# Final attention and expert loop: pairwise ordering of Gelu and Exp, earlier hidden products and gating, and a separate release semaphore for the expert sum

A Trainium2 kernel in raw Bass, reviewed for correctness before it was run.

## The reference

~~~python
import numpy as np
import jax
import jax.numpy as jnp
def _softmax(x, axis=-1):
    return jax.nn.softmax(x, axis=axis)
def _gelu(x):
    return jax.nn.gelu(x, approximate=True)
def _silu(x):
    return jax.nn.silu(x)
def _sigmoid(x):
    return jax.nn.sigmoid(x)
def _layernorm(x, axis=-1, eps=1e-05):
    m = jnp.mean(x, axis=axis, keepdims=True)
    v = jnp.var(x, axis=axis, keepdims=True)
    return (x - m) / jnp.sqrt(v + eps)
def _scatter_add(tgt, idx, src, axis=0):
    return tgt.at[idx].add(src)
def _segment_sum(src, seg, n):
    return jax.ops.segment_sum(src, seg, n)
kernel_name = 'mk_recurrent_d2_jaxref_r8_e3ce61'
def setup_inputs(seed: int=0):
    np.random.seed(seed)
    _w = jnp.asarray
    def _L0_attn_setup():
        import jax, jax.numpy as jnp
        import numpy as np
        key = jax.random.key(seed)
        k1, k2, k3, k4, k5 = jax.random.split(key, 5)
        B, L, D = (4, 512, 128)
        return {'x': jax.random.normal(k1, (B, L, D), dtype=jnp.float32), 'phazor': jax.random.normal(k2, (D, 2), dtype=jnp.float32), 'phazor_init': jax.random.normal(k3, (D, 2), dtype=jnp.float32), 'last_conv_re': jax.random.normal(k4, (D,), dtype=jnp.float32), 'last_conv_im': jax.random.normal(k5, (D,), dtype=jnp.float32)}
    _L0_attn_in = _L0_attn_setup()
    def _L0_ffn_setup():
        import jax, jax.numpy as jnp
        import numpy as np
        H = 128
        E = 32
        TOP_K = 4
        I = 96
        I_SH = 256
        SCALE = 0.02
        key = jax.random.key(seed)
        ks = jax.random.split(key, 9)
        inp = {'hidden_states': jax.random.normal(ks[0], (2, 64, H), dtype=jnp.float32), 'router_w': jax.random.normal(ks[1], (H, E), dtype=jnp.float32) * SCALE, 'w_gate': jax.random.normal(ks[2], (E, H, I), dtype=jnp.float32) * SCALE, 'w_up': jax.random.normal(ks[3], (E, H, I), dtype=jnp.float32) * SCALE, 'w_down': jax.random.normal(ks[4], (E, I, H), dtype=jnp.float32) * SCALE, 'sh_gate': jax.random.normal(ks[5], (H, I_SH), dtype=jnp.float32) * SCALE, 'sh_up': jax.random.normal(ks[6], (H, I_SH), dtype=jnp.float32) * SCALE, 'sh_down': jax.random.normal(ks[7], (I_SH, H), dtype=jnp.float32) * SCALE, 'sh_gate_w': jax.random.normal(ks[8], (H, 1), dtype=jnp.float32) * SCALE}
        return inp
    _L0_ffn_in = _L0_ffn_setup()
    def _L1_attn_setup():
        import jax, jax.numpy as jnp
        import numpy as np
        DIM = 128
        B, S = (4, 512)
        key = jax.random.key(seed)
        ks = jax.random.split(key, 7)
        s = 1.0 / np.sqrt(DIM)
        return {'x': jax.random.normal(ks[0], (B, S, DIM), dtype=jnp.float32), 'wq': jax.random.uniform(ks[1], (DIM, DIM), minval=-s, maxval=s, dtype=jnp.float32), 'bq': jax.random.uniform(ks[2], (DIM,), minval=-s, maxval=s, dtype=jnp.float32), 'wk': jax.random.uniform(ks[3], (DIM, DIM), minval=-s, maxval=s, dtype=jnp.float32), 'bk': jax.random.uniform(ks[4], (DIM,), minval=-s, maxval=s, dtype=jnp.float32), 'wv': jax.random.uniform(ks[5], (DIM, DIM), minval=-s, maxval=s, dtype=jnp.float32), 'bv': jax.random.uniform(ks[6], (DIM,), minval=-s, maxval=s, dtype=jnp.float32)}
    _L1_attn_in = _L1_attn_setup()
    def _L1_ffn_setup():
        import jax, jax.numpy as jnp
        import numpy as np
        E = 8
        TOP_K = 2
        H = 128
        I = 64
        B, S = (2, 256)
        def _moe_forward(hidden_states, w_gate, w_fc, w_proj):
            b, s, h = hidden_states.shape
            x = hidden_states.reshape(-1, h)
            T = x.shape[0]
            router_logits = x @ w_gate.T
            topk_vals, topk_idx = jax.lax.top_k(router_logits, TOP_K)
            router_weights = jax.nn.softmax(topk_vals.astype(jnp.float32), axis=-1).astype(x.dtype)
            gates = jnp.zeros((T, E), x.dtype).at[jnp.arange(T)[:, None], topk_idx].add(router_weights)
            hmid = jax.nn.gelu(jnp.einsum('th,eih->tei', x, w_fc), approximate=False)
            y = jnp.einsum('tei,ehi->teh', hmid, w_proj)
            out = jnp.einsum('teh,te->th', y, gates)
            return out.reshape(b, s, h)
        key = jax.random.key(seed)
        k0, k1, k2, k3 = jax.random.split(key, 4)
        std = 0.02
        return {'hidden_states': jax.random.normal(k0, (B, S, H), dtype=jnp.float32), 'w_gate': jax.random.normal(k1, (E, H), dtype=jnp.float32) * std, 'w_fc': jax.random.normal(k2, (E, I, H), dtype=jnp.float32) * std, 'w_proj': jax.random.normal(k3, (E, H, I), dtype=jnp.float32) * (std / np.sqrt(48.0))}
    _L1_ffn_in = _L1_ffn_setup()
    _d = {'L0_attn_x': _L0_attn_in['x'], 'L0_attn_phazor': _L0_attn_in['phazor'], 'L0_attn_phazor_init': _L0_attn_in['phazor_init'], 'L0_attn_last_conv_re': _L0_attn_in['last_conv_re'], 'L0_attn_last_conv_im': _L0_attn_in['last_conv_im'], 'L0_ffn_router_w': _L0_ffn_in['router_w'], 'L0_ffn_w_gate': _L0_ffn_in['w_gate'], 'L0_ffn_w_up': _L0_ffn_in['w_up'], 'L0_ffn_w_down': _L0_ffn_in['w_down'], 'L0_ffn_sh_gate': _L0_ffn_in['sh_gate'], 'L0_ffn_sh_up': _L0_ffn_in['sh_up'], 'L0_ffn_sh_down': _L0_ffn_in['sh_down'], 'L0_ffn_sh_gate_w': _L0_ffn_in['sh_gate_w'], 'L1_attn_wq': _L1_attn_in['wq'], 'L1_attn_bq': _L1_attn_in['bq'], 'L1_attn_wk': _L1_attn_in['wk'], 'L1_attn_bk': _L1_attn_in['bk'], 'L1_attn_wv': _L1_attn_in['wv'], 'L1_attn_bv': _L1_attn_in['bv'], 'L1_ffn_w_gate': _L1_ffn_in['w_gate'], 'L1_ffn_w_fc': _L1_ffn_in['w_fc'], 'L1_ffn_w_proj': _L1_ffn_in['w_proj']}
    _x0 = _d['L0_attn_x']
    _d['L0_attn_x'] = jax.random.normal(jax.random.fold_in(jax.random.key(seed), 1), (16, 256, 128), dtype=_x0.dtype)
    del _x0
    return _d
def reference(L0_attn_x, L0_attn_phazor, L0_attn_phazor_init, L0_attn_last_conv_re, L0_attn_last_conv_im, L0_ffn_router_w, L0_ffn_w_gate, L0_ffn_w_up, L0_ffn_w_down, L0_ffn_sh_gate, L0_ffn_sh_up, L0_ffn_sh_down, L0_ffn_sh_gate_w, L1_attn_wq, L1_attn_bq, L1_attn_wk, L1_attn_bk, L1_attn_wv, L1_attn_bv, L1_ffn_w_gate, L1_ffn_w_fc, L1_ffn_w_proj):
    def _L0_attn_ref(x, phazor, phazor_init, last_conv_re, last_conv_im):
        import jax, jax.numpy as jnp
        import numpy as np
        B, L, D = x.shape
        in_dtype = x.dtype
        x = x.astype(jnp.float32)
        ph = jax.lax.complex(phazor[:, 0], phazor[:, 1])
        ph_init = jax.lax.complex(phazor_init[:, 0], phazor_init[:, 1])
        last_conv = jax.lax.complex(last_conv_re, last_conv_im)
        mag = jnp.abs(ph)
        ph = ph / mag * jnp.exp(-mag)
        t = jnp.arange(L)[:, None]
        prog = ph[None, :] ** t
        filt = prog * ph_init[None, :]
        filt_fft = jnp.fft.fft(filt, n=2 * L, axis=0)
        x_fft = jnp.fft.fft(x, n=2 * L, axis=1)
        conv = jnp.fft.ifft(filt_fft[None, :, :] * x_fft, axis=1)[:, :L, :]
        conv_with_past = conv + last_conv[None, None, :] * prog[None, :, :] * ph[None, None, :]
        return conv_with_past.real.astype(in_dtype)
    def _L0_ffn_ref(hidden_states, router_w, w_gate, w_up, w_down, sh_gate, sh_up, sh_down, sh_gate_w):
        import jax, jax.numpy as jnp
        import numpy as np
        H = 128
        E = 32
        TOP_K = 4
        I = 96
        I_SH = 256
        SCALE = 0.02
        orig_shape = hidden_states.shape
        x = hidden_states.reshape(-1, H)
        logits = x @ router_w
        probs = jax.nn.softmax(logits, axis=-1)
        topk_w, topk_idx = jax.lax.top_k(probs, TOP_K)
        topk_w = topk_w / jnp.sum(topk_w, axis=-1, keepdims=True)
        combine = jnp.sum(jax.nn.one_hot(topk_idx, E, dtype=x.dtype) * topk_w[..., None], axis=1)
        g = jnp.einsum('th,ehi->tei', x, w_gate)
        u = jnp.einsum('th,ehi->tei', x, w_up)
        act = jax.nn.silu(g) * u
        eo = jnp.einsum('tei,eih->teh', act, w_down)
        routed = jnp.einsum('te,teh->th', combine, eo)
        sh = jax.nn.silu(x @ sh_gate) * (x @ sh_up) @ sh_down
        sh = sh * jax.nn.sigmoid(x @ sh_gate_w)
        return (routed + sh).reshape(orig_shape)
    def _L1_attn_ref(x, wq, bq, wk, bk, wv, bv):
        import jax, jax.numpy as jnp
        import numpy as np
        DIM = 128
        B, S = (4, 512)
        scale = x.shape[-1] ** (-0.5)
        q = x @ wq.T + bq
        k = x @ wk.T + bk
        v = x @ wv.T + bv
        scores = jnp.einsum('bqd,bkd->bqk', q, k) * scale
        attn = jax.nn.softmax(scores, axis=-1)
        return jnp.einsum('bqk,bkd->bqd', attn, v)
    def _L1_ffn_ref(hidden_states, w_gate, w_fc, w_proj):
        import jax, jax.numpy as jnp
        import numpy as np
        E = 8
        TOP_K = 2
        H = 128
        I = 64
        B, S = (2, 256)
        def _moe_forward(hidden_states, w_gate, w_fc, w_proj):
            b, s, h = hidden_states.shape
            x = hidden_states.reshape(-1, h)
            T = x.shape[0]
            router_logits = x @ w_gate.T
            topk_vals, topk_idx = jax.lax.top_k(router_logits, TOP_K)
            router_weights = jax.nn.softmax(topk_vals.astype(jnp.float32), axis=-1).astype(x.dtype)
            gates = jnp.zeros((T, E), x.dtype).at[jnp.arange(T)[:, None], topk_idx].add(router_weights)
            hmid = jax.nn.gelu(jnp.einsum('th,eih->tei', x, w_fc), approximate=False)
            y = jnp.einsum('tei,ehi->teh', hmid, w_proj)
            out = jnp.einsum('teh,te->th', y, gates)
            return out.reshape(b, s, h)
        return _moe_forward(hidden_states, w_gate, w_proj=w_proj, w_fc=w_fc)
    x = L0_attn_x
    xn = _layernorm(x, axis=-1)
    s = _L0_attn_ref(xn, L0_attn_phazor, L0_attn_phazor_init, L0_attn_last_conv_re, L0_attn_last_conv_im)
    g = _silu(_L0_ffn_ref(xn, L0_ffn_router_w, L0_ffn_w_gate, L0_ffn_w_up, L0_ffn_w_down, L0_ffn_sh_gate, L0_ffn_sh_up, L0_ffn_sh_down, L0_ffn_sh_gate_w))
    x = x + s * g
    xn = _layernorm(x, axis=-1)
    s = _L1_attn_ref(xn, L1_attn_wq, L1_attn_bq, L1_attn_wk, L1_attn_bk, L1_attn_wv, L1_attn_bv)
    g = _silu(_L1_ffn_ref(xn, L1_ffn_w_gate, L1_ffn_w_fc, L1_ffn_w_proj))
    x = x + s * g
    return x
_drawn_inputs = setup_inputs
def setup_inputs(seed=0):
    import zlib
    import numpy as np
    out = dict(_drawn_inputs(seed))
    spreads = {}
    factors = {'L0_attn_phazor': 8.0,
     'L0_attn_phazor_init': 8.0,
     'L0_attn_last_conv_re': 64.0,
     'L0_attn_last_conv_im': 64.0,
     'L0_ffn_router_w': 8.0,
     'L0_ffn_w_gate': 8.0,
     'L0_ffn_w_up': 8.0,
     'L0_ffn_w_down': 8.0,
     'L0_ffn_sh_gate': 8.0,
     'L0_ffn_sh_up': 8.0,
     'L0_ffn_sh_down': 8.0,
     'L0_ffn_sh_gate_w': 8.0,
     'L1_attn_wq': 26.516,
     'L1_attn_bq': 64.0,
     'L1_attn_wk': 26.343,
     'L1_attn_wv': 26.65,
     'L1_attn_bv': 64.0,
     'L1_ffn_w_gate': 28.404,
     'L1_ffn_w_fc': 29.662,
     'L1_ffn_w_proj': 26.127,
     'L1_attn_bk': 8.0}
    for name, (base, spread) in spreads.items():
        noise = np.random.default_rng([zlib.crc32(name.encode()), seed]).standard_normal(out[name].shape)
        drawn = base * np.exp(spread * noise) if base else spread * noise
        out[name] = jnp.asarray(drawn.astype(out[name].dtype))
    for name, factor in factors.items():
        out[name] = (out[name] * factor).astype(out[name].dtype)
    return out
~~~

## The kernel before

This version passed the check below.

Parts that the change does not touch are left out, as marked.

~~~python
from contextlib import ExitStack
import concourse.bass as bass
from concourse import mybir
ALU = mybir.AluOpType
ACT = mybir.ActivationFunctionType
AX = mybir.AxisListType
F32 = mybir.dt.float32
BF16 = mybir.dt.bfloat16
I32 = mybir.dt.int32
U32 = mybir.dt.uint32
P = 128
SEQ = 256
NSEQ = 16
NT = NSEQ * SEQ // P
GT = 4
NG = NT // GT
GW = GT * P
E0, I0, TOP0 = 32, 96, 4
ISH = 256
E1, I1 = 8, 64
CH1 = E1 * I1 // P
NH = 2
HT = NT // NH
ST = -(-(HT * P * TOP0 + E0 * (P - 1)) // P // GT) * GT
SG = ST // GT
FSEQ = NSEQ // 2
VW = P + 1
NORM_AT = {2: 3, 4: 4, 6: 5, 8: 6, 10: 7}
BATCHES = ((0, 2), (2, 1), (3, 1), (4, 1), (5, 1), (6, 1), (7, 1))
BT = 8
EARLY = 2
EPS = 1e-5
FIRST = 2
SCALE = float(P) ** -0.5
# ... lines 35 to 56 left out
def summed(b):
    for ahead in (2, 1):
        if b > 0 and turned(b + ahead) is not None:
            return 2 * turned(b + ahead) + 2 - ahead
    return None
# ... lines 62 to 82 left out
def build(nc, x, phazor, phazor_init, last_re, last_im, router_w, w_gate, w_up, w_down, sh_gate, sh_up,
          sh_down, sh_gate_w, wq, bq, wk, bk, wv, bv, w_gate1, w_fc, w_proj, out):
    slot_rows = [nc.dram_tensor(f"slot_rows{r}", [ST * P, P], F32, kind="Internal").ap() for r in range(NH)]
    expert_rows = [nc.dram_tensor(f"expert_rows{r}", [ST * P, P], F32, kind="Internal").ap() for r in range(NH)]
# ... lines 87 to 91 left out
    with ctx:
        def sb(name, shape, dt=F32):
            return ctx.enter_context(nc.sbuf_tensor(name, shape, dt))
        def sem(name):
            return ctx.enter_context(nc.semaphore(name))
# ... lines 97 to 173 left out
        gath = [buf[:, u * 2 * TOP0 * P:(u + 1) * 2 * TOP0 * P].rearrange("p (n d) -> p n d", d=P)
                for buf in (onehot[:].rearrange("p n e -> p (n e)"), route_tmp[:].rearrange("p a n -> p (a n)"))
                for u in range(2)]
        hg = [rows_4[:, 2 * u:2 * u + 2, :].rearrange("p a (b n) -> p (a b) n", n=SEQ) for u in range(2)]
        s_rec = tab_tmp
        xn1 = rec[:].rearrange("p c (a d) -> p (c a) d", d=P)
# ... lines 180 to 198 left out
        gT = [logits[:].rearrange("p t e -> p (t e)").bitcast(BF16)[:, u * BT * P:(u + 1) * BT * P]
              for u in range(2)]
        nmx = sb("nmx", [P, 2])
        den = sb("den", [P, 2])
        rden = sb("rden", [P, 2])
        pr = hs_h[1]
        pT = hs_t[1]
        mth = sb("mth", [P, SEQ])
        mg = sb("mg", [P, 2, P])
        o_sb = [sb(f"o_sb{u}", [P, 2, P]) for u in range(2)]
        bv_all, bv_rest = mth[0:3, 0:VW], mg[:].rearrange("p a d -> p (a d)")[0:3, 0:VW]
        bv_parts = o_sb[0][0:3, :, :].rearrange("p a d -> p (a d)").bitcast(BF16)[:, 0:3 * VW].rearrange("p (k d) -> p k d", k=3)
        fin = [raw_fc[:, 2 * u:2 * u + 2, :] for u in range(2)]
        ps = ctx.enter_context(nc.psum_tensor("ps", [P, 8, 512], F32))
        def bank(n, width=512):
            return ps[:, n, 0:width]
        x_in = [sem(f"x_in{g}") for g in range(NG)]
# ... lines 216 to 269 left out
        c_xn = sem("c_xn")
        c_xnT = sem("c_xnT")
        c_xn_kept = sem("c_xn_kept")
        c_lg = sem("c_lg")
        c_lgs = sem("c_lgs")
        d_qk = sem("d_qk")
        d_v = sem("d_v")
        d_h = sem("d_h")
        d_qks = sem("d_qks")
        d_vs = sem("d_vs")
        d_hg = sem("d_hg")
        d_gd = sem("d_gd")
        d_gth = sem("d_gth")
        d_gate = sem("d_gate")
        d_gT = sem("d_gT")
        d_gTs = sem("d_gTs")
        d_gb = sem("d_gb")
        d_hs = sem("d_hs")
        d_s = sem("d_s")
        d_nmx = sem("d_nmx")
        biases = sem("biases")
        parts_zero = sem("parts_zero")
        d_p = sem("d_p")
        d_pT = sem("d_pT")
        d_pTs = sem("d_pTs")
        d_o = sem("d_o")
        d_os = sem("d_os")
        d_rden = sem("d_rden")
        d_moe = sem("d_moe")
        d_mth = sem("d_mth")
        d_fin = sem("d_fin")
        stored = [sem(f"stored{u}") for u in range(2)]
        N_W = 12
        N_FILL = 6
        RANKS_AFTER, IDS_AFTER = 2, 6
        N = NH * SG
        def half_starts(n):
            return n % SG == 0
        def half_ends(n):
            return n % SG == SG - 1
        def turned_s(n):
            b = EARLY - 1 + n // 2
            return b if n and n % 2 == 0 and b < NSEQ else None
        def norm_step(n):
            since = n - (NH * SG + 1 - 5 * FSEQ // 2)
            return (since // 5, since % 5) if since >= 0 else (0, -1)
        def down_bank(n):
            return 0 if n == N - 1 else 6
        block = ctx.enter_context(nc.Block())
        @block.sync
        def _(sp):
            for t, (a, b, src) in enumerate(((0, 2, phazor), (2, 4, phazor_init),
                                             (4, 5, last_re.rearrange("(d a) -> d a", a=1)),
                                             (5, 6, last_im.rearrange("(d a) -> d a", a=1)))):
                sp.dma_start(phz[:, a:b], src).then_inc(phz_in, 16)
            for g in range(NG):
                sp.dma_start(x_tok[:, g * GT:(g + 1) * GT, :],
                             x_rows[:, g * GT:(g + 1) * GT, :]).then_inc(x_in[g], 16)
            sp.dma_start(rw[:, 0:E0], router_w).then_inc(rw_in, 16)
            sp.dma_start(rw[:, E0:E0 + 1], sh_gate_w).then_inc(rw_in, 16)
            n = 0
            for dst, src in (
                (raw_g1[:], w_gate1),
# ... lines 333 to 365 left out
            def load(r, it, slot):
                if not (isinstance(it, int) and it < 4 and r == 0):
                    sp.wait_ge(e_xT, r * SG + it - 4 + 1)
                sp.dma_start(rows[slot], slot_groups[r][bass.ds(it, 1), :, :]
                             .rearrange("a p n -> (a p) n")).then_inc(rows_in[slot], 16)
            LAG = 7
            for r in range(NH):
# ... lines 373 to 376 left out
                for it in range(8):
                    if r and it in (2, 3):
                        store(r - 1, SG - 4 + it, it)
                    load(r, it, it % 4)
# ... lines 381 to 386 left out
            def store_out(b, u):
                sp.wait_ge(d_fin, b + 1)
                sp.dma_start(out_rows[bass.ds(b, 1), :, :, :].rearrange("a p t d -> (a p) t d"),
                             fin[u]).then_inc(stored[u], 16)
# ... lines 391 to 470 left out
        def _(pe):
# ... lines 472 to 481 left out
            def ranks(r):
                pe.wait_ge(pool_c, 7)
                w = GT * E0
                for g in range(HT // GT):
                    pe.wait_ge(picked_ready, r * HT // GT + g + 1)
                    of = picked[:, g * GT * TOP0:(g + 1) * GT * TOP0, :].rearrange("p (t k) e -> p t k e", k=TOP0)
                    for to, rows_before in ((6, not_before), (7, ones_bf)):
                        for k in range(TOP0):
                            if to == 6:
                                into, chosen = ps[:, 6, g * w:(g + 1) * w], of[:, :, k, :]
                            else:
                                into = bank(7).rearrange("p (e t) -> p e t", t=HT)[:, :, g * GT:(g + 1) * GT]
                                chosen = of[:, :, k, :].rearrange("p t e -> p e t")
                            mm = pe.matmul(into, rows_before[:], chosen, start=(k == 0), stop=(k == TOP0 - 1))
# ... lines 496 to 543 left out
            def shared_out(it, u):
                pe.wait_ge(sh_hid, it + 1)
                if not (isinstance(it, int) and it < 2):
                    pe.wait_ge(sh_done, it - 1)
                for j in range(2):
# ... lines 549 to 552 left out
            def turn_s(b):
                pe.wait_ge(recurred, b + 1)
                if not (isinstance(b, int) and b == 0):
                    pe.wait_ge(s_tok, b)
                for j in range(2):
                    mm = pe.transpose(ps[:, 7, j * P:(j + 1) * P], s_rec[:, j * P:(j + 1) * P], ident[:])
                mm.then_inc(s_ps, 1)
            HS = NSEQ // NH
# ... lines 561 to 602 left out
            def down(n, u, e, first=False):
                pe.wait_ge(e_aTs, n + 1)
                if not first and n < N - 1:
                    pe.wait_ge(e_out, n)
                for j in range(GT):
# ... lines 608 to 647 left out
            def stage_e(n, turn=None):
                e_down = None if half_starts(n) else ids((n - 1) * GT)
                e_next = None if half_ends(n) else ids((n + 1) * GT)
                if e_next is not None:
                    gate_up(n + 1, (n + 1) % 2, e_next, n == 0)
                if e_next is not None and not half_ends(n + 1):
                    rows_T(n + 2, (n + 2) % 4, (n + 2) // 4 + 1)
                act_T(n, n % 2, n == 0)
# ... lines 656 to 662 left out
                return xn_tok[:, b * 2:b * 2 + 2, :]
            def project(b):
                pe.wait_ge(c_xn_kept, b // 2 + 1)
                if b:
                    pe.wait_ge(d_nmx, b)
                pe.matmul(ps[:, 6 if b else 1, 0:SEQ], w1T[:, 0:P], turned_rows(b), start=True, stop=True).then_inc(d_qk, 1)
            def values(b):
                if b:
                    pe.wait_ge(d_vs, b)
                for j in range(2):
                    pe.matmul(ps[:, 7, j * VW:(j + 1) * VW], ones_bf[:], bv_rows[:], start=True, stop=False)
                    mm = pe.matmul(ps[:, 7, j * VW:(j + 1) * VW], turned_rows(b)[:, j, :], w1T[:, P:P + VW],
                                   start=False, stop=True)
                mm.then_inc(d_v, 1)
            for n in range(N):
                q, step = norm_step(n)
                turn = None
                if turned_s(n) is not None:
                    turn = lambda: turn_s(turned_s(n))
                if q and step == 1:
                    turn = lambda: turn_between(q - 1)
                if q and step == 2:
                    turn = lambda: logits_between(q - 1)
                if n == N - 1:
                    turn = first_products
                if half_starts(n):
                    start_half(n)
                stage_e(n, turn)
            def expert_sum(b, u, first):
                pe.wait_ge(d_hs, b + 1)
                if not first:
                    pe.wait_ge(d_fin, b)
                for j in range(2):
                    for c in range(CH1):
                        mm = pe.matmul(ps[:, 3, j * P:(j + 1) * P], hg[u][:, c, j * P:(j + 1) * P], prT[:, c, :],
                                       start=(c == 0), stop=(c == CH1 - 1))
                mm.then_inc(d_moe, 1)
            def turn_gates(k):
                pe.wait_ge(d_gate, k + 1)
                for j in range(4 * BATCHES[k][1]):
                    mm = pe.matmul(ps[:, j // 4, (j % 4) * P:(j % 4 + 1) * P],
                                   gate_parts[:, j, :, :].rearrange("p a e -> p (a e)"), ident_bf[:],
                                   start=True, stop=True)
                mm.then_inc(d_gT, 1)
            pe.wait_ge(sel_in, 32)
            pe.wait_ge(biases, 2)
            def scores(b):
                pe.wait_ge(d_qks, b + 1)
                for j in range(2):
                    mm = pe.matmul(ps[:, 6, j * SEQ:(j + 1) * SEQ], key_of[:, j * P:(j + 1) * P], turned_rows(b),
                                   start=True, stop=True)
                mm.then_inc(d_s, 1)
            def hidden_of(b):
                if b:
                    pe.wait_ge(d_hg, b)
                for c in range(CH1):
                    mm = pe.matmul(ps[:, 4 + c // 2, (c % 2) * SEQ:(c % 2 + 1) * SEQ], fcT[:, c, :], turned_rows(b),
                                   start=True, stop=True)
                mm.then_inc(d_h, 1)
            def turn_shares(b):
                pe.wait_ge(d_p, b + 1)
                if b:
                    pe.wait_ge(d_os, b)
                for k in range(2):
                    for j in range(2):
                        mm = pe.transpose(ps[:, 2, k * SEQ + j * P:k * SEQ + (j + 1) * P],
                                          pr[:, j, k * P:(k + 1) * P], ident[:])
                mm.then_inc(d_pT, 1)
            def spread_gates(b, batch, place):
                pe.wait_ge(d_gTs, batch + 1)
                for c in range(CH1):
                    mm = pe.matmul(ps[:, c // 2, (c % 2) * SEQ:(c % 2 + 1) * SEQ], expert_sel[:, c, :],
                                   gT[batch % 2][:, place * SEQ:(place + 1) * SEQ], start=True, stop=True)
                mm.then_inc(d_gb, 1)
            def output(b, u):
                pe.wait_ge(d_pTs, b + 1)
                for j in range(2):
                    for k in range(2):
                        mm = pe.matmul(ps[:, 2, j * P:(j + 1) * P], pT[:, k, j * P:(j + 1) * P],
                                       v_sb[u][:, k, 0:P], start=(k == 0), stop=(k == 1))
                mm.then_inc(d_o, 1)
            pe.wait_ge(e_out, N - 1)
            scores(0)
            pe.wait_ge(e_act, N)
            hidden_of(0)
            pe.wait_ge(e_out, N)
            for b in range(NSEQ):
                u = b % 2
                if b:
                    hidden_of(b)
                if b:
                    pe.wait_ge(d_hs, b)
                batch, place = batch_of(b)
                if b + 1 < NSEQ:
                    project(b + 1)
                if turned(b - 2) is not None:
                    gate_logits(turned(b - 2))
                if b:
                    expert_sum(b - 1, 1 - u, b == 1)
                if place == 0:
                    turn_gates(batch)
                if b + 1 < NSEQ:
                    values(b + 1)
                turn_shares(b)
                spread_gates(b, batch, place)
                if b + 1 < NSEQ:
                    scores(b + 1)
                if turned(b - 1) is not None:
                    pe.wait_ge(d_vs, b + 2)
                    turn_xn(turned(b - 1))
                output(b, u)
            expert_sum(NSEQ - 1, 1, False)
        @block.scalar
        def _(sc):
            a = nc.scalar
            chain = Chain(sc, act_link)
            sc.wait_ge(mag_ready, 1)
            sc.wait_ge(pool_c, 7)
            a.activation(cs[:, 4:5], cs[:, 3:4], ACT.Exp).then_inc(exp_ready, 1)
            a.activation(decay_t1[:], iota_t1[:], ACT.Exp, scale=cs[:, 3:4]).then_inc(exp_ready, 1)
            sc.wait_ge(exp_ready, 1)
            steps = iota_t1[:].rearrange("p (a t) -> p a t", a=1).to_broadcast([P, 2, SEQ])
            chain.link(a.activation(decay[:], steps, ACT.Identity, bias=cs[:, 4:5], scale=0.0))
            a.activation(decay[:, :, 0:1], steps[:, :, 0:1], ACT.Copy, scale=0.0).then_inc(decay_ready, 1)
            def copy_logits(it):
                sc.wait_ge(lg_ps, it + 1)
                a.copy(logits[:, it * GT:(it + 1) * GT, :].rearrange("p t e -> p (t e)"),
                       bank(2 + it % 2, GT * (E0 + 1))).then_inc(lg_sb, 1)
            def exp_top(r):
                sc.wait_ge(tw_in, r + 1)
                a.activation(tw[:], tw[:], ACT.Exp).then_inc(tw_exp, 1)
            def copy_half(r):
                for it in range(r * NG // NH, (r + 1) * NG // NH):
                    sc.wait_ge(xT_ps, it + 1)
                    a.copy(xnT[:, it * GW:(it + 1) * GW], bank(it % 2)).then_inc(xT_sb, 1)
                    if it % (NG // NH):
                        copy_logits(it - 1)
                copy_logits((r + 1) * NG // NH - 1)
                sc.wait_ge(lg_sb, (r + 1) * NG // NH)
                a.activation(sh_gate_t[:, r * HT:(r + 1) * HT], logits[:, r * HT:(r + 1) * HT, E0],
                             ACT.Sigmoid).then_inc(sh_gated, 1)
            copy_half(0)
            exp_top(0)
            sc.wait_ge(wT_ps, 4)
            a.copy(w1T[:], bank(2, 2 * P + 2)).then_inc(wT_sb, 1)
            a.copy(fcT[:].rearrange("p a b -> p (a b)"), bank(3)).then_inc(wT_sb, 1)
            a.copy(prT[:].rearrange("p a b -> p (a b)"), bank(4)).then_inc(wT_sb, 1)
            a.copy(g1T[:], bank(5, E1))
            a.copy(bv_all, ps[0:3, 5, P:P + VW]).then_inc(wT_sb, 1)
            def stage_s(it, u):
                sc.wait_ge(sh_ps, it + 1)
                if it >= 2:
                    sc.wait_ge(sh_hid, it - 1)
                a.activation(hs_t[u][:].rearrange("p a t -> p (a t)"), bank(2 * u), ACT.Silu).then_inc(sh_silu, 1)
            def copy_s(b):
                sc.wait_ge(s_ps, b + 1)
# ... lines 819 to 827 left out
            def copy_xT(n, u):
                sc.wait_ge(e_xT, n + 1)
                if not (isinstance(n, int) and n < 2):
                    sc.wait_ge(e_gu, n - 1)
                a.copy(exT[u], bank(0)).then_inc(e_xTs, 1)
            def silu_gate(n, u):
                sc.wait_ge(e_gu, n + 1)
                if not (isinstance(n, int) and n < 2):
                    sc.wait_ge(e_act, n - 1)
                a.activation(sg[u][:].rearrange("p (a b) i -> p a b i", a=2),
                             ps[:, 1 + 2 * u:3 + 2 * u, :].rearrange("p a (b i) -> p a b i", b=2)[:, :, :, 0:I0],
                             ACT.Silu).then_inc(e_sg, 1)
            def copy_out(n, slot, rnd):
                sc.wait_ge(e_dn, n + 1)
                if not (isinstance(rnd, int) and rnd == 0):
                    sc.wait_ge(e_stored[slot], rnd * 16)
                a.copy(eo[slot], bank(down_bank(n))).then_inc(e_out, 1)
            for r in range(NH):
                sc.wait_ge(filled[r], 16 * N_FILL)
            def copy_aT(n, u):
                sc.wait_ge(e_aT, n + 1)
                if not (isinstance(n, int) and n < 2):
                    sc.wait_ge(e_dn, n - 1)
                a.copy(actT[u][:], ps[0:I0, 5, :]).then_inc(e_aTs, 1)
# ... lines 852 to 854 left out
            def copy_xn(p):
                sc.wait_ge(c_xnT, p + 1)
                a.copy(xn_tok[:, bass.ds(p * 4, 4), :].rearrange("p a d -> p (a d)"), bank(7)).then_inc(c_xn_kept, 1)
            def copy_gate_logits(p):
                a.copy(lg1[:, bass.ds(p * 4, 4), :].rearrange("p a e -> p (a e)"),
# ... lines 860 to 865 left out
                copy_xT(n + 1, (n + 1) % 2)
                silu_gate(n, n % 2)
            def stage_e(n, turn=None, after=None):
                if not half_ends(n):
                    silu_gate(n + 1, (n + 1) % 2)
                if not half_ends(n) and not half_ends(n + 1):
                    copy_xT(n + 2, n % 2)
                copy_aT(n, n % 2)
                if turn is not None:
                    turn()
                if not half_starts(n):
                    copy_out(n - 1, (n - 1) % 4, (n - 1) // 4)
                if half_ends(n):
                    copy_out(n, n % 4, n // 4)
                if after is not None:
                    after()
            def shift_projected(b):
                sc.wait_ge(d_qk, b + 1)
                if b:
                    sc.wait_ge(d_s, b)
                a.activation(key_of, ps[:, 6 if b else 1, 0:SEQ], ACT.Identity, bias=w1T[:, 2 * P + 1:2 * P + 2],
                             scale=-SCALE).then_inc(d_qks, 1)
            def keep_values(b, u):
                sc.wait_ge(d_v, b + 1)
                if b >= 2:
                    sc.wait_ge(d_o, b - 1)
                a.copy(v_sb[u], ps[:, 7, 0:2 * VW].rearrange("p (a d) -> p a d", a=2)).then_inc(d_vs, 1)
            def first_kept():
                sc.wait_ge(biases, 2)
                shift_projected(0)
                keep_values(0, 0)
            def tanh_gates(k):
                sc.wait_ge(d_gd, k + 1)
                a.activation(gth[:], gd[:], ACT.Tanh, scale=0.5).then_inc(d_gth, 1)
            for n in range(N):
                q, step = norm_step(n)
                turn = after = None
                if turned_s(n) is not None:
                    turn = lambda: copy_s(turned_s(n))
                if q == 0 and step == 0:
                    sc.wait_ge(sent[0], 16 * HT * TOP0)
                if q and step == 1:
                    turn = lambda: copy_xn(q - 1)
                if q and step == 2:
                    turn = lambda: logits_between(q - 1, q)
                if step == 2 and q < FSEQ // 2 - 1:
                    after = lambda: silu_f(q)
                if step == 0 and q == FSEQ // 2 - 1:
                    after = lambda: tanh_gates(0)
                if n == N - 1:
                    turn = first_kept
                    sc.wait_ge(sent[1], 16 * HT * TOP0)
                if half_starts(n):
                    start_half(n)
                stage_e(n, turn, after)
            def tanh_f(p):
                sc.wait_ge(c_f, 2 * p + 2)
                a.activation(f_act, f_sb, ACT.Tanh, scale=0.5).then_inc(c_fact, 1)
            def tanh_moe(b, first):
                sc.wait_ge(d_moe, b + 1)
                if not first:
                    sc.wait_ge(d_fin, b)
                a.activation(mth[:], bank(3, SEQ), ACT.Tanh, scale=0.5).then_inc(d_mth, 1)
            def weigh_output(b, u):
                sc.wait_ge(d_rden, b + 1)
                sc.wait_ge(d_o, b + 1)
                if b >= 2:
                    sc.wait_ge(d_fin, b - 1)
                for j in range(2):
                    last = a.activation(o_sb[u][:, j, :], ps[:, 2, j * P:(j + 1) * P], ACT.Copy,
                                        scale=rden[:, j:j + 1])
                last.then_inc(d_os, 1)
            sc.wait_ge(biases, 2)
            for b in range(NSEQ):
                u = b % 2
                sc.wait_ge(d_nmx, b + 1)
                for j in range(2):
                    last = a.activation(pr[:, j, :], pr[:, j, :], ACT.Exp,
                                        bias=nmx[:, j:j + 1], scale=-1.0, accum_out=den[:, j:j + 1])
                last.then_inc(d_p, 1)
                if b + 1 < NSEQ:
                    shift_projected(b + 1)
                sc.wait_ge(d_h, b + 1)
                if b >= 2:
                    sc.wait_ge(d_moe, b - 1)
                a.activation(hg[u], ps[:, 4:6, :].rearrange("p a (b n) -> p (a b) n", b=2),
                             ACT.Gelu).then_inc(d_hg, 1)
                batch, place = batch_of(b)
                if place == 0:
                    sc.wait_ge(d_gT, batch + 1)
                    n = BATCHES[batch][1]
                    a.copy(gT[batch % 2][:, 0:n * 2 * SEQ],
                           ps[:, 0:n, :].rearrange("p a n -> p (a n)")).then_inc(d_gTs, 1)
                sc.wait_ge(d_pT, b + 1)
                a.copy(pT[:].rearrange("p a b -> p (a b)"), bank(2)).then_inc(d_pTs, 1)
                if turned(b - 2) is not None:
                    sc.wait_ge(d_v, b + 2)
                    copy_gate_logits(turned(b - 2))
                if b + 1 < NSEQ:
                    keep_values(b + 1, 1 - u)
                if b:
                    tanh_moe(b - 1, b == 1)
                if b and gated(b - 1) is not None:
                    tanh_gates(gated(b - 1))
                if turned(b + 1) is not None:
                    tanh_f(turned(b + 1))
                if turned(b - 1) is not None:
                    copy_xn(turned(b - 1))
                weigh_output(b, u)
            tanh_moe(NSEQ - 1, False)
        @block.vector
        def _(dve):
            v = nc.vector
            chain = Chain(dve, dve_link)
            link = chain.link
            v.memset(zeros[:, 0:GW], 0.0).then_inc(zero_set, 1)
            v.memset(ones_bf[:], 1.0)
            v.memset(ones[:], 1.0)
# ... lines 984 to 1013 left out
            def route(r, beside=None):
# ... lines 1015 to 1036 left out
                link(v.tensor_tensor_scan(cum_em.rearrange("p e t -> p (e t)"), not_first.rearrange("p e t -> p (e t)"),
                                          bank(7), 0.0, ALU.mult, ALU.add))
                beside(4)
                link(v.tensor_scalar(cnt_i[:], cum_em[:, :, HT - 1], float(P - 1), None, ALU.add))
# ... lines 1041 to 1086 left out
            def shared_hidden(it):
# ... lines 1088 to 1091 left out
                v.tensor_tensor(hs_h[u][:].rearrange("p a t -> p (a t)"), hs_t[u][:].rearrange("p a t -> p (a t)"),
                                bank(2 * u + 1), ALU.mult).then_inc(sh_hid, 1)
            def shared_gated(it):
                dve.wait_ge(sh_dn, it + 1)
# ... lines 1096 to 1105 left out
            def recurrence(it, turn):
                xg = xnT[:, bass.ds(it * SEQ, SEQ)]
                flat = rec[:].rearrange("p a t -> p (a t)")
                if turn == 0:
                    if not (isinstance(it, int) and it == 0):
                        dve.wait_ge(recurred, it)
                    link(v.tensor_tensor(rec[:], twice(xg), trig[:, :, 0:SEQ], ALU.mult))
                    link(v.tensor_tensor_scan(flat, decay[:].rearrange("p a t -> p (a t)"), flat, 0.0,
                                              ALU.mult, ALU.add))
                    link(v.tensor_tensor(rec[:], rec[:], out_cs[:], ALU.mult))
                else:
                    link(v.tensor_tensor(rec[:, 0, :], rec[:, 0, :], rec[:, 1, :], ALU.add))
                    if not (isinstance(it, int) and it == 0):
                        dve.wait_ge(s_ps, it)
                    v.tensor_tensor(s_rec[:], rec[:, 0, :], past[:], ALU.add).then_inc(recurred, 1)
# ... lines 1121 to 1139 left out
            HS = NSEQ // NH
# ... lines 1141 to 1162 left out
            def hidden(n, u):
                dve.wait_ge(e_sg, n + 1)
                if not (isinstance(n, int) and n < 2):
                    dve.wait_ge(e_aT, n - 1)
                v.tensor_tensor(act[u][:].rearrange("p (a b) i -> p a b i", a=2),
# ... lines 1168 to 1170 left out
            def sum_step(b, n, marks):
# ... lines 1172 to 1177 left out
                ins = v.scalar_tensor_tensor(out=into, in0=gath[b % 4][:, j * TOP0 + k, :],
                                             scalar=w[:, j * TOP0 + k:j * TOP0 + k + 1],
                                             in1=into if k else sh_tok[:, b * 2 + j, :], op0=ALU.mult, op1=ALU.add)
                if k < TOP0 - 1:
                    marks.append(chain.mark(ins))
# ... lines 1183 to 1190 left out
            def mix(p, tanh):
# ... lines 1192 to 1194 left out
                dve.wait_ge(s_tok, NSEQ)
                link(v.tensor_tensor(f_sb, f_sb if tanh else f_act, xnT[:, p * 2 * SEQ:(p + 1) * 2 * SEQ]
                                     .rearrange("p (a d) -> p a d", d=P), ALU.mult))
                xb = x_tok[:, p * 4:(p + 1) * 4, :]
                link(v.scalar_tensor_tensor(out=xb, in0=f_sb, scalar=0.5 if tanh else 1.0, in1=xb,
                                            op0=ALU.mult, op1=ALU.add))
            def stats1(p):
# ... lines 1202 to 1207 left out
            def rstd1(beside=None):
                marks = []
                lk = link if beside is None else chain.link_beside(lambda n: sum_step(beside, n, marks), 2 * TOP0)
                lk(v.tensor_scalar(v1[:], mv1[:, :, 1], EPS, None, ALU.add))
                rsqrt_steps(nc, lk, r1[:], v1[:], t1[:])
# ... lines 1213 to 1233 left out
            def make_gates(k):
# ... lines 1235 to 1245 left out
                if k:
                    dve.wait_ge(d_gT, k)
                else:
                    dve.wait_ge(parts_zero, 1)
                with nc.allow_low_precision("three bfloat16 parts hold a float32 exactly"):
                    link(v.tensor_copy(pa[:, :, 0, :], ga))
                    link(v.tensor_tensor(ga, ga, pa[:, :, 0, :], ALU.subtract))
                    link(v.tensor_copy(pa[:, :, 1, :], ga))
                    v.tensor_tensor(pa[:, :, 2, :], ga, pa[:, :, 1, :], ALU.subtract).then_inc(d_gate, 1)
            hidden(0, 0)
            for n in range(N):
                q, step = norm_step(n)
                b = turned_s(n + 1)
                if b is not None:
                    recurrence(b, 0)
                elif turned_s(n) is not None:
                    recurrence(turned_s(n), 1)
                if q and step == 0:
                    norm1(q - 1)
                if q == FSEQ // 2 - 1 and step == 0:
                    top_gates(0)
                if step == 1:
                    sum_experts(2 * q)
                if q < FSEQ // 2 - 1:
                    if step == 2:
                        sum_experts(2 * q + 1)
                    if step == 3:
                        mix(q, False)
                        stats1(q)
                    if step == 4:
                        rstd1()
                if n == SG - 1:
                    split_biases()
                if n + 1 < N:
                    hidden(n + 1, (n + 1) % 2)
            def finish(b, u, first, used):
                dve.wait_ge(d_mth, b + 1)
                link(v.scalar_tensor_tensor(out=mg[:].rearrange("p a d -> p (a d)"), in0=mth[:], scalar=1.0,
                                            in1=bank(3, SEQ), op0=ALU.add, op1=ALU.mult))
                dve.wait_ge(d_os, b + 1)
                link(v.tensor_tensor(mg[:], mg[:], o_sb[u][:], ALU.mult))
                if not first:
                    dve.wait_ge(stored[u], 16 * used)
                v.scalar_tensor_tensor(out=fin[u], in0=mg[:], scalar=0.5, in1=x_tok[:, bass.ds(b * 2, 2), :],
                                       op0=ALU.mult, op1=ALU.add).then_inc(d_fin, 1)
            def least(b, u):
                dve.wait_ge(d_s, b + 1)
                dve.wait_ge(d_vs, b + 1)
                for j in range(2):
                    last = v.tensor_scalar(pr[:, j, :], ps[:, 6, j * SEQ:(j + 1) * SEQ], v_sb[u][:, j, P:VW], None,
                                           ALU.add, ALU.min, accum_out=nmx[:, j:j + 1])
                last.then_inc(d_nmx, 1)
            def gate_hidden(b, u):
                dve.wait_ge(d_gb, b + 1)
                dve.wait_ge(d_hg, b + 1)
                v.tensor_tensor(hg[u], hg[u], ps[:, 0:2, :].rearrange("p a (b n) -> p (a b) n", b=2),
                                ALU.mult).then_inc(d_hs, 1)
            make_gates(0)
            least(0, 0)
            for b in range(NSEQ):
                u = b % 2
                if turned(b) is not None:
                    stats1(turned(b))
                    rstd1(summed(b))
                elif summed(b) is not None:
                    sum_experts(summed(b))
                dve.wait_ge(d_p, b + 1)
                if b:
                    dve.wait_ge(d_os, b)
                v.reciprocal(rden[:], den[:]).then_inc(d_rden, 1)
                gate_hidden(b, u)
                if b + 1 < NSEQ:
                    least(b + 1, 1 - u)
                if b:
                    finish(b - 1, 1 - u, b <= 2, (b - 1) // 2)
                if b and gated(b - 1) is not None:
                    make_gates(gated(b - 1))
                if gated(b) is not None:
                    top_gates(gated(b))
                if turned(b) is not None:
                    norm1(turned(b))
                if turned(b + 1) is not None:
                    mix(turned(b + 1), True)
            finish(NSEQ - 1, 1, False, NSEQ // 2 - 1)
_INS = ['L0_attn_x', 'L0_attn_phazor', 'L0_attn_phazor_init', 'L0_attn_last_conv_re', 'L0_attn_last_conv_im',
        'L0_ffn_router_w', 'L0_ffn_w_gate', 'L0_ffn_w_up', 'L0_ffn_w_down', 'L0_ffn_sh_gate', 'L0_ffn_sh_up',
        'L0_ffn_sh_down', 'L0_ffn_sh_gate_w', 'L1_attn_wq', 'L1_attn_bq', 'L1_attn_wk', 'L1_attn_bk',
        'L1_attn_wv', 'L1_attn_bv', 'L1_ffn_w_gate', 'L1_ffn_w_fc', 'L1_ffn_w_proj']
_OUTS = [((NSEQ, SEQ, P), 'float32')]
def kernel(**inputs):
    import numpy as _np
    import concourse.bacc as _bacc
    from concourse import mybir as _mybir
    from concourse.bass_utils import run_bass_kernel_spmd as _run
    nc = _bacc.Bacc("TRN2", target_bir_lowering=False, num_devices=1)
    arrays, args = {}, []
    for name in _INS:
        a = _np.ascontiguousarray(inputs[name])
        arrays[f"in_{name}_dram"] = a
        args.append(nc.dram_tensor(f"in_{name}_dram", a.shape, _mybir.dt.from_np(a.dtype), kind="ExternalInput").ap())
    for i, (shape, dtype) in enumerate(_OUTS):
        dt = _mybir.dt.from_np(_np.dtype(dtype))
        args.append(nc.dram_tensor(f"out_{i}_dram", shape, dt, kind="ExternalOutput").ap())
# ... lines 1349 to 1353 left out
~~~

## The change

The change alternates the order of Exp and Gelu on ScalarE between even and odd sequences, so that neighbouring trips share an activation table set and fewer table loads occur. To feed the early Gelu of an odd sequence, TensorE issues that sequence's hidden products at the end of the preceding even trip. VectorE gates the hidden values before it takes the reciprocal. A new semaphore, `d_moe_read`, frees PSUM bank 3 and `mth` as soon as they have been read, instead of after the whole finishing step.

~~~diff
--- before.py
+++ after.py
@@ -297,8 +297,9 @@
         d_rden = sem("d_rden")
         d_moe = sem("d_moe")
         d_mth = sem("d_mth")
         d_fin = sem("d_fin")
+        d_moe_read = sem("d_moe_read")
         stored = [sem(f"stored{u}") for u in range(2)]
         N_W = 12
         N_FILL = 6
         RANKS_AFTER, IDS_AFTER = 2, 6
@@ -690,9 +691,9 @@
                 stage_e(n, turn)
             def expert_sum(b, u, first):
                 pe.wait_ge(d_hs, b + 1)
                 if not first:
-                    pe.wait_ge(d_fin, b)
+                    pe.wait_ge(d_moe_read, b)
                 for j in range(2):
                     for c in range(CH1):
                         mm = pe.matmul(ps[:, 3, j * P:(j + 1) * P], hg[u][:, c, j * P:(j + 1) * P], prT[:, c, :],
                                        start=(c == 0), stop=(c == CH1 - 1))
@@ -747,9 +748,9 @@
             hidden_of(0)
             pe.wait_ge(e_out, N)
             for b in range(NSEQ):
                 u = b % 2
-                if b:
+                if b and not u:
                     hidden_of(b)
                 if b:
                     pe.wait_ge(d_hs, b)
                 batch, place = batch_of(b)
@@ -769,8 +770,10 @@
                     scores(b + 1)
                 if turned(b - 1) is not None:
                     pe.wait_ge(d_vs, b + 2)
                     turn_xn(turned(b - 1))
+                if not u:
+                    hidden_of(b + 1)
                 output(b, u)
             expert_sum(NSEQ - 1, 1, False)
         @block.scalar
         def _(sc):
@@ -893,8 +896,22 @@
             def first_kept():
                 sc.wait_ge(biases, 2)
                 shift_projected(0)
                 keep_values(0, 0)
+            def exponentials(b):
+                sc.wait_ge(d_nmx, b + 1)
+                for j in range(2):
+                    last = a.activation(pr[:, j, :], pr[:, j, :], ACT.Exp,
+                                        bias=nmx[:, j:j + 1], scale=-1.0, accum_out=den[:, j:j + 1])
+                last.then_inc(d_p, 1)
+                if b + 1 < NSEQ:
+                    shift_projected(b + 1)
+            def gelu(b, u):
+                sc.wait_ge(d_h, b + 1)
+                if b >= 2:
+                    sc.wait_ge(d_moe, b - 1)
+                a.activation(hg[u], ps[:, 4:6, :].rearrange("p a (b n) -> p (a b) n", b=2),
+                             ACT.Gelu).then_inc(d_hg, 1)
             def tanh_gates(k):
                 sc.wait_ge(d_gd, k + 1)
                 a.activation(gth[:], gd[:], ACT.Tanh, scale=0.5).then_inc(d_gth, 1)
             for n in range(N):
@@ -923,9 +940,9 @@
                 a.activation(f_act, f_sb, ACT.Tanh, scale=0.5).then_inc(c_fact, 1)
             def tanh_moe(b, first):
                 sc.wait_ge(d_moe, b + 1)
                 if not first:
-                    sc.wait_ge(d_fin, b)
+                    sc.wait_ge(d_moe_read, b)
                 a.activation(mth[:], bank(3, SEQ), ACT.Tanh, scale=0.5).then_inc(d_mth, 1)
             def weigh_output(b, u):
                 sc.wait_ge(d_rden, b + 1)
                 sc.wait_ge(d_o, b + 1)
@@ -937,20 +954,14 @@
                 last.then_inc(d_os, 1)
             sc.wait_ge(biases, 2)
             for b in range(NSEQ):
                 u = b % 2
-                sc.wait_ge(d_nmx, b + 1)
-                for j in range(2):
-                    last = a.activation(pr[:, j, :], pr[:, j, :], ACT.Exp,
-                                        bias=nmx[:, j:j + 1], scale=-1.0, accum_out=den[:, j:j + 1])
-                last.then_inc(d_p, 1)
-                if b + 1 < NSEQ:
-                    shift_projected(b + 1)
-                sc.wait_ge(d_h, b + 1)
-                if b >= 2:
-                    sc.wait_ge(d_moe, b - 1)
-                a.activation(hg[u], ps[:, 4:6, :].rearrange("p a (b n) -> p (a b) n", b=2),
-                             ACT.Gelu).then_inc(d_hg, 1)
+                if u:
+                    gelu(b, u)
+                    exponentials(b)
+                else:
+                    exponentials(b)
+                    gelu(b, u)
                 batch, place = batch_of(b)
                 if place == 0:
                     sc.wait_ge(d_gT, batch + 1)
                     n = BATCHES[batch][1]
@@ -1279,10 +1290,11 @@
                 if n + 1 < N:
                     hidden(n + 1, (n + 1) % 2)
             def finish(b, u, first, used):
                 dve.wait_ge(d_mth, b + 1)
-                link(v.scalar_tensor_tensor(out=mg[:].rearrange("p a d -> p (a d)"), in0=mth[:], scalar=1.0,
-                                            in1=bank(3, SEQ), op0=ALU.add, op1=ALU.mult))
+                v.scalar_tensor_tensor(out=mg[:].rearrange("p a d -> p (a d)"), in0=mth[:], scalar=1.0,
+                                       in1=bank(3, SEQ), op0=ALU.add, op1=ALU.mult).then_inc(d_moe_read, 1)
+                dve.wait_ge(d_moe_read, b + 1)
                 dve.wait_ge(d_os, b + 1)
                 link(v.tensor_tensor(mg[:], mg[:], o_sb[u][:], ALU.mult))
                 if not first:
                     dve.wait_ge(stored[u], 16 * used)
@@ -1308,13 +1320,13 @@
                     stats1(turned(b))
                     rstd1(summed(b))
                 elif summed(b) is not None:
                     sum_experts(summed(b))
+                gate_hidden(b, u)
                 dve.wait_ge(d_p, b + 1)
                 if b:
                     dve.wait_ge(d_os, b)
                 v.reciprocal(rden[:], den[:]).then_inc(d_rden, 1)
-                gate_hidden(b, u)
                 if b + 1 < NSEQ:
                     least(b + 1, 1 - u)
                 if b:
                     finish(b - 1, 1 - u, b <= 2, (b - 1) // 2)
~~~

## The check

The check is the build for the chip, then a run in the instruction-level simulator with its race detector on. The run must end, and the outputs must be finite and agree with the reference within bounds. The ways it can end:

A. it passes
B. a data race: two accesses to the same memory (SBUF, PSUM or DRAM) that nothing orders, a PSUM bank conflict among them
C. a semaphore race: a wait that different increments can meet, or an increment or clear that is not ordered with a wait and can change what the wait sees
D. deadlock or hang: instructions wait on each other for ever, whether the build finds the cycle, the simulator stops, or the run times out
E. NaN or inf turns up in an output or on the way
F. wrong values: finite, but they differ from the reference by more than the check allows
G. a read of memory that was never written or still holds another tile's data, or an access out of bounds
H. the build refuses the kernel: no space, an operand or instruction that the hardware rules do not allow, or a check of the builder such as low-precision accumulation
I. the chip stops the program with an error

## The review, before the run

**Hidden products, banks 4 and 5.** `hidden_of` is still called once per sequence: 0 before the loop, evens 2..14 at the top of a trip, odds 1..15 from `if not u: hidden_of(b + 1)`. The increments of `d_h` therefore still arrive in order, and `gelu(b)` waits for `b + 1`. Only `gelu` reads these banks, and `hidden_of(b)` waits `d_hg >= b`, so `gelu(b-1)` has finished reading. The early call needs rows of sequence b+1 with b even. These lie in the same four-block group as b, and `project(b)` or `project(b + 1)` already waited `c_xn_kept, b // 2 + 1`. Hoisting only odd sequences keeps this true.

**`hg[u]`.** `gelu(b)` overwrites it after `d_moe >= b - 1`, so `expert_sum(b-2)` has read it. For odd b that sum was issued in TensorE's trip b-1, so the wait is met early. `gelu(1)` has no such wait, but `d_h >= 2` places it after all earlier TensorE reads of `rows_4`. On VectorE, the only work that newly runs unordered with an odd `gelu(b)` is `least(b)`. That touches `pr`, `nmx`, `v_sb` and bank 6, none of which `gelu` uses.

**Gating before the reciprocal.** `gate_hidden(b)` waits `d_gb` and `d_hg` at `b + 1`, which are its real producers. `spread_gates(b)` follows `turn_shares(b)`, which already waited `d_p >= b + 1` and `d_os >= b`, so no ordering is lost. Banks 0 and 1 are rewritten only after `pe.wait_ge(d_hs, b)`. The reciprocal keeps its own waits for `den` and `rden`. `exponentials(b+1)` rewrites `den` after `weigh_output(b)`, which waited `d_rden >= b + 1`. `least(b+1)` rewrites `nmx` after VectorE's `d_p` wait.

**`d_moe_read`.** Only VectorE increments it, once per `finish`, reaching b+1 after `finish(b)`. `expert_sum(b)` and `tanh_moe(b)` wait for b, so `finish(b-1)` has read both bank 3 and `mth`. The ScalarE read of bank 3 is covered as well, because `finish` waited `d_mth` first. The last users wait for 15, which `finish(14)` supplies in trip 15. The self-wait at `b + 1` replaces the removed `link`, so `mg` is complete before it is multiplied.

**What the old `d_fin` wait also covered.** `o_sb[u]` is protected by the unchanged `d_fin, b - 1` in `weigh_output`. `fin` is protected by `stored`. In the final loop `mth` has no reader other than the first instruction of `finish`.

**Deadlock, trip 0 into trip 1.**
- `hidden_of(1)` needs `gelu(0)`, which needs `hidden_of(0)` and `project(1)`. Both are earlier on TensorE.
- `output(0)` then needs the `pT` copy, which follows `gelu(0)` and needs only `turn_shares(0)`.
- `weigh_output(0)` needs the reciprocal, which follows `gate_hidden(0)`. That needs `spread_gates(0)`, already issued.
- `gelu(1)` finds `d_h = 2`. `exponentials(1)` needs `least(1)`, which needs `scores(1)` and `keep_values(1)` from trip 0.

**Deadlock, later trips.** An even trip needs `gelu(b-1)`, which is now earlier in ScalarE's trip. `project(b+1)` needs `gate_hidden(b-1)` and `least(b)`, both in VectorE's trip b-1. No cycle closes.

**Bank 7 and the logits.** `turn_xn` runs only in odd trips and `gate_logits` only in even ones. Their order against `values` is unchanged.

**Numerics and build.** The operations, operands and dtypes are unchanged. One semaphore is added.

The place that deserves the least trust is the set of buffer aliases in the omitted lines, above all anything that shares `rows_4` or that leaned on `d_fin` indirectly. The visible ordering does not depend on them.

A 0.93, B 0.025, C 0.005, D 0.02, E 0.003, F 0.007, G 0.003, H 0.005, I 0.002.

Forecast: A

## The result

The version failed with a data race.

~~~text
RaceCondition: Single-core race (core 0)
WRITE(mg) without proper synchronization with prior op READ(mg) which is DVE instruction #1063, but this WRITE is only synchronized with DVE instructions through #1062.
Prior Instruction I-9903 : DVE TensorScalarPtr wait:S[stored1]>=96 out=[dt.float32@raw_fc_set+256:[[512, 128], [1, 256]]] in=[dt.float32@mg_set:[[256, 128], [1, 256]], 0.5, dt.float32@x_tok_set+3328:[[4096, 128], [1, 256]]] op0=AluOpType.mult reverse0=False op1=AluOpType.add reverse1=False apply_transpose=False is_tensor_scalar_addr=False is_scalar_tensor_tensor=True is_tensor_tensor_scan=False negate_second_output=False  update:S[d_fin]++1
Current Instruction I-9911 : DVE TensorScalarPtr wait:S[d_mth]>=15 out=[dt.float32@mg_set:[[256, 128], [1, 256]]] in=[dt.float32@mth_set:[[256, 128], [1, 256]], 1, dt.float32@ps_set+1536:[[4096, 128], [1, 256]]] op0=AluOpType.add reverse0=False op1=AluOpType.mult reverse1=False apply_transpose=False is_tensor_scalar_addr=False is_scalar_tensor_tensor=True is_tensor_tensor_scan=False negate_second_output=False  update:S[d_moe_read]++1
~~~

## The repair

A later version passed the same check. Against the failing version:

~~~diff
--- before.py
+++ after.py
@@ -1285,18 +1285,20 @@
                         stats1(q)
                     if step == 4:
                         rstd1()
                 if n == SG - 1:
                     split_biases()
                 if n + 1 < N:
                     hidden(n + 1, (n + 1) % 2)
             def finish(b, u, first, used):
                 dve.wait_ge(d_mth, b + 1)
+                if b:
+                    dve.wait_ge(d_fin, b)
                 v.scalar_tensor_tensor(out=mg[:].rearrange("p a d -> p (a d)"), in0=mth[:], scalar=1.0,
                                        in1=bank(3, SEQ), op0=ALU.add, op1=ALU.mult).then_inc(d_moe_read, 1)
                 dve.wait_ge(d_moe_read, b + 1)
                 dve.wait_ge(d_os, b + 1)
                 link(v.tensor_tensor(mg[:], mg[:], o_sb[u][:], ALU.mult))
                 if not first:
                     dve.wait_ge(stored[u], 16 * used)
                 v.scalar_tensor_tensor(out=fin[u], in0=mg[:], scalar=0.5, in1=x_tok[:, bass.ds(b * 2, 2), :],
                                        op0=ALU.mult, op1=ALU.add).then_inc(d_fin, 1)
~~~

## Why

**The fault.** `finish` writes `mg` in its first instruction and reads it in its last, `v.scalar_tensor_tensor(out=fin[u], in0=mg[:], ...).then_inc(d_fin, 1)`. There is one `mg` for all trips: `mg = sb("mg", [P, 2, P])`. So the first instruction of `finish(b)` must come after the last of `finish(b-1)`, a write after a read on the same engine.

**What ordered it before.** `tanh_moe(b)` waited `d_fin, b`, and `expert_sum(b)` did the same. `finish(b)` starts with `dve.wait_ge(d_mth, b + 1)`, and `d_mth` is raised by `tanh_moe(b)`. The path was: last instruction of `finish(b-1)`, `d_fin`, ScalarE, `d_mth`, VectorE. No wait on that path named `mg`; the order was a by-product of protecting bank 3 and `mth`.

**What the change did.** Both waits became `d_moe_read, b`. That semaphore is raised by the first instruction of `finish(b-1)`, two instructions before the last read of `mg`. The `d_moe_read` wait on the path through `d_mth` proves no more about `finish(b-1)` than that bank 3 and `mth` were read.

**The message, counted out.**
- The current instruction waits `S[d_mth]>=15`, so b + 1 = 15 and it is the first instruction of `finish(14)`, issued in trip 15.
- The prior one waits `S[stored1]>=96`, so u = 1 and used = 6. Its `x_tok` offset 3328 is 26 × 128, which is block 2 × 13. It is the last instruction of `finish(13)`, issued in trip 14.
- "only synchronized ... through #1062" fits the linked multiply that stands directly before the read, #1063.

In trip 15 VectorE also waits `d_os` at 15 before the reciprocal. `weigh_output(14)` behind it waited `d_fin` at 13, which is `finish(12)`, one sequence short. `d_rden` and `d_hs`, at the values waited for on these paths, carry nothing newer than trip 14's instructions before `finish(13)`. `least` is not called in trip 15. The wait on `d_moe_read` inside `finish(14)` comes after the write.

**The repair.** `if b:` with `dve.wait_ge(d_fin, b)` stands before the write. `finish(b-1)` brings `d_fin` to b with the very instruction that reads `mg`, so the write cannot start before that read has completed. This is a real ordering, not a way around the check. It cannot deadlock on itself, since the producer is earlier in the same queue. For b = 0 no earlier `finish` exists. TensorE and ScalarE keep the earlier release through `d_moe_read`.

**What has nothing to do with it.** The swap of `gelu` and `exponentials`, the earlier `hidden_of` and the earlier `gate_hidden` all stand unchanged in the version that passes. The removed `link` on the first instruction is not the cause either. It ordered that write before the multiply, and the self-wait on `d_moe_read` does the same.

**Not settled.** The lost order concerns every b ≥ 1, yet the report names `finish(14)`. A likely reason is that in other trips linked VectorE work (`sum_experts`, `rstd1`, `make_gates` and the like) falls between two calls and brings the engine up to date with itself. The bodies of `turned` and `gated` are left out, so how many trips were exposed cannot be counted.

## On a chip

Harm is unlikely but not excluded by anything shown. The Trainium skill's page "VectorE: DVE Perf Modes" measures stale data for a same-engine read after a write with no semaphore and says one intervening VectorE op removes it; it gives no measurement for a write after a read. By the code, `gate_hidden(15)` and the reciprocal stand between the two reported accesses in one in-order queue.

## The review in hindsight

The review asked the right question under "What the old `d_fin` wait also covered" and then answered it for `o_sb`, `fin` and `mth` only. `mg` is missing from that list. Elsewhere `mg` appears once: "so `mg` is complete before it is multiplied". That settles the read after the write within one call and assumes the next call's write is ordered.

The visible code showed otherwise. `mg` is a single buffer, its last reader is the instruction that raises `d_fin`, and its next writer stands, within `finish`, behind `dve.wait_ge(d_mth, b + 1)` alone. Walking back from `d_mth` gives `tanh_moe(b)`, then `d_moe` and `d_moe_read`, then `expert_sum(b)` with `d_hs` and `d_moe_read`. None of these reaches `d_fin` at b. The only `d_fin` wait left on ScalarE in the printed code, in `weigh_output`, is `b - 1`, one too low.

The review did name anything "that leaned on `d_fin` indirectly" as least trusted. It placed that risk in the omitted lines and closed with "The visible ordering does not depend on them", whereas the dependent buffer was in the function being edited. Its account of the hoisted products, the gating order and the deadlock paths agrees with the repaired version, which keeps all three.

## What to carry to other kernels

When a wait is moved to a semaphore that is raised earlier, list every buffer touched between the new point of release and the old one, not only the buffers the wait seems to guard. Include buffers that a single engine both writes and reads: this race detector can want an explicit order for a write after a read by compute instructions of one engine, as by VectorE here, even within one in-order queue. For a single-buffered temporary in a loop, walk back from the waits before its first write until they reach its last reader in the previous trip.
